# A change to a kernel

A Trainium2 kernel in raw Bass. Each change is traced through the code before it is run; then its result is given, and at the end why.

## The inputs

From the reference program:

~~~python
kernel_name = 'mk_conv_attn_hybrid_d2_conv_nhwc256_r4_900e4d'
~~~

The reference program's inputs, by name, type and shape:

~~~text
x: float32 [16, 56, 56, 64]
L0_conv_gamma: float32 [1, 1, 1, 64]
L0_conv_beta: float32 [1, 1, 1, 64]
L1_attn_gamma: float32 [64]
L1_attn_beta: float32 [64]
L1_ffn_router_w: float32 [8, 64]
L1_ffn_w1: float32 [8, 64, 64]
L1_ffn_b1: float32 [8, 64]
L1_ffn_w2: float32 [8, 64, 64]
L1_ffn_b2: float32 [8, 64]
~~~

## The kernel

This version passes the check below. Parts that the changes do not touch are left out, as marked.

~~~python
import concourse.bass as bass
from concourse import mybir
from contextlib import ExitStack
H = 2
BLK = 64
NB = 7
CH = NB * BLK
TAIL = (NB - 1) * BLK
MOVES = 2 * H
C = 64
WIN = 16
KEYS = BLK + 2 * WIN
E = 8
EM = E + 1
PARTS = 3
CP = 32
M_GROUP = 16
ITERS = 5
EPS_W = 1e-5
EPS_LN = 1e-5
SLOT2 = [0, 1, 0, 1, 0, 1, 2]
SLOT3 = [0, 1, 2, 0, 1, 2, 3]
NX = 4
ROUTE_GEXP = 3
OUTSIDE = 16384.0
def hybrid_kernel(nc, x, g0, b0, g1, b1v, rw, w1, b1, w2, b2, k_eye, k_fold, k_group, k_block, k_band,
                  k_rank, k_sel, out):
    f32, bf16, f32r = mybir.dt.float32, mybir.dt.bfloat16, mybir.dt.float32r
    ALU, ACT, AX = mybir.AluOpType, mybir.ActivationFunctionType, mybir.AxisListType
    IMGS, HH, WW, _ = x.shape
    NP = IMGS // H
    TOK = HH * WW
    CPI = TOK // CH
    G = NP * CPI
    N = IMGS * TOK
    PTOK = H * TOK // 128
    assert CPI == 7 and G % 2 == 0 and NP >= NX and PTOK * 128 == H * TOK
    SCALE = float(C) ** -0.5
    CUT = 2 * C * (PTOK // 8)
    PIECES = [(0, CUT), (CUT, 2 * CUT), (2 * CUT, 3 * CUT), (3 * CUT, PTOK * C)]
# ... lines 41 to 44 left out
    spill = nc.dram_tensor("tn_spill", (G, 128, CH), f32).ap()
    ctx = ExitStack()
    with ctx:
        def sb(name, shape, dt=f32):
            return ctx.enter_context(nc.sbuf_tensor(name, shape, dt))
        def pb(name, shape):
            return ctx.enter_context(nc.psum_tensor(name, shape, f32))
        def sem(name):
            return ctx.enter_context(nc.semaphore(name))
        resid = sb("resid", [128, G * CH])
        comb = sb("comb", [128, G * NB * EM])
        eye = sb("eye", [128, 128])
# ... lines 57 to 59 left out
        outside = sb("outside", [KEYS, 4 * H * BLK], bf16)
        eye_h = sb("eye_h", [128, 128], bf16)
# ... lines 62 to 73 left out
        ARENA = 9016
        arena = sb("arena", [128, ARENA])
        logits = sb("logits", [128, NB * CPI, E])
        def carve(at, shape, dt=f32, rows=128, base=arena, size=ARENA):
            n = 1
            for d in shape:
                n *= d
            cols = n if dt != bf16 else (n + 1) // 2
            assert at[0] + cols <= size, (at, n)
            view = base[0:rows, at[0]:at[0] + cols]
            at[0] += cols
            if dt != f32:
                view = view.bitcast(dt)
            if len(shape) == 2:
                view = view.rearrange("p (a b) -> p a b", a=shape[0])
            if len(shape) == 3:
                view = view.rearrange("p (a b c) -> p a b c", a=shape[0], b=shape[1])
            return view
        x1 = carve([0], [NX, PTOK * C], base=resid, size=G * CH)
        at = [4 * CH]
# ... lines 94 to 114 left out
        gam0 = carve(at, [C], rows=64)
        at = [0]
        x2 = carve(at, [4, CH])
        keys_t = carve(at, [7, CH + 2 * WIN])
        qry = carve(at, [3, NB, H * BLK])
        at = [ARENA - 3 * NB * CPI * E]
        pick = carve(at, [3, NB * CPI * E]).rearrange("p k (t e) -> p k t e", e=E)
        at3 = [0]
# ... lines 123 to 125 left out
        y3 = carve(at3, [CH])
        fin = carve(at3, [2, CH])
# ... lines 128 to 131 left out
        with nc.sbuf_tensor("yb", [128, CPI, NB, C + 1], f32) as yb:
# ... lines 133 to 135 left out
        xt_s = sb("xt_s", [128, CH])
        xn_s = sb("xn_s", [128, NB, C])
        v_s = sb("v_s", [KEYS, NB, H, C + 1])
        prob = sb("prob", [KEYS, NB, H * BLK])
        sq = sb("sq", [128, 2, NB, C + 1])
        t_s = sb("t_s", [128, 3, NB, C])
        tn_s = sb("tn_s", [128, 3, NB, C])
        tnt_s = sb("tnt_s", [128, 3, CH])
        st = sb("st", [128, NB, 6])
        sm = sb("sm", [128, 10, 3, NB])
        top = sb("top", [128, 5, NB * CPI])
        p01 = pb("p01", [128, 2, 512])
        p2 = pb("p2", [128, 512])
        p34 = pb("p34", [128, 2, 512])
        p56 = pb("p56", [128, 2, 512])
# ... lines 151 to 153 left out
        s_zero, s_prep, s_prep_pool = sem("zeroed"), sem("prep_done"), sem("prep_pool")
# ... lines 155 to 157 left out
        s_xt, s_xts, s_y, s_ys, s_yb = sem("xt"), sem("xt_copied"), sem("y"), sem("y_copied"), sem("yb")
        s_v, s_w, s_ln, s_r, s_n = sem("norm_steps"), sem("norm_var"), sem("norm_log"), sem("norm_rsqrt"), sem("norm_newton")
        s_red, s_xn = sem("pv_squares_summed"), sem("xn")
        s_xnt, s_kts, s_xnts = sem("xn_t"), sem("keys_copied"), sem("keys_and_queries_copied")
        s_vt, s_vs, s_s, s_p, s_o = sem("v"), sem("v_copied"), sem("scores"), sem("probs"), sem("pv")
        s_sqy, s_sq, s_t = sem("y_squared"), sem("pv_squared"), sem("t_scaled")
        s_ws, s_wc, s_bc = sem("weight_sums"), sem("weights_centered"), sem("bias_centered")
        s_t2, s_tn, s_mr = sem("t2"), sem("tn"), sem("mean_scaled")
        s_res, s_tnt, s_tnts, s_l, s_ls = sem("resid"), sem("tn_t"), sem("tn_t_copied"), sem("logits"), sem("logits_copied")
        s_sp = [sem(f"spilled{i}") for i in range(3)]
        s_top, s_gap, s_gexp, s_comb = sem("top_steps"), sem("top_gap"), sem("top_exp"), sem("combined")
        s_ti = [sem(f"tn_in{i}") for i in range(2)]
        s_hi, s_lo, s_cs, s_cpt = sem("tn_hi"), sem("tn_lo"), sem("comb_steps"), sem("comb_parts")
        s_ct, s_cts, s_ctd = sem("comb_t"), sem("comb_t_copied"), sem("comb_t_doubled")
        s_h, s_g, s_c, s_gm = sem("hidden"), sem("gelu"), sem("weights_spread"), sem("gated")
        s_l2, s_y3s, s_tt, s_fin = sem("second_layer"), sem("expert_sum_copied"), sem("back_t"), sem("fin")
        s_out = [sem(f"stored{i}") for i in range(2)]
        def wait(eng, s, n):
            if not isinstance(n, int) or n > 0:
                eng.wait_ge(s, n)
        def walk(eng, step, period, chunks, skew, after=lambda c: None):
            assert chunks % period == 0 and skew <= period
            for c in range(period):
                step(c, c, lambda d, c=c: d <= c)
            with eng.Fori(1, chunks // period) as i:
                for c in range(period):
                    step(i * period + c, c, lambda d: True)
            for c in range(skew):
                step(chunks + c, c, lambda d, c=c: d > c)
                after(c)
        def pieces(tokens, g, tile):
            for h in range(H):
                yield (tile[:, 0:TAIL].rearrange("p (b h c) -> p b h c", b=NB // 2, h=H)[:, :, h],
                       tokens[g, 0:TAIL, h].rearrange("(b p) c -> p b c", p=128))
                yield tile[64 * h:64 * h + 64, TAIL:], tokens[g, TAIL:, h]
        def prv(c, d):
            return (c - d) % CPI
        def norms(has):
            lo = 0 if has(0) else 1 if has(3) else 2
            hi = 3 if has(4) else 2 if has(3) else 1
            return lo, hi
        def route_image(g, c):
            im = g // 7 - (1 if c == 6 else 2)
            return im if 0 <= im < NP - 1 and c != 5 else None
        blk = ctx.enter_context(nc.Block())
        @blk.sync
        def _(sp):
            def load(n):
                pieces = PIECES if n in s_x1p else [(0, PTOK * C)]
                for k, (lo, hi) in enumerate(pieces):
                    sp.dma_start(x1[:, n % NX, lo:hi], x_pairs[n][:, lo:hi])\
                      .then_inc(s_x1[n % NX] if k == len(pieces) - 1 else s_x1p[n][k], 16)
            for n in range(NX):
                load(n)
            for dst, src in ((eye[:, :], k_eye), (fold, k_fold), (group, k_group),
                             (block, k_block), (band[:, :], k_band),
                             (rank[:, :], k_rank.partition_broadcast(128)),
                             (gam0, g0.rearrange("a b c d -> (a b c d)").partition_broadcast(64)),
                             (bias_f[:, H * C:H * C + C], b0.rearrange("a b c d -> (a b c d)").partition_broadcast(128)),
                             (gam1[:, :], g1.partition_broadcast(128)),
                             (bet1[:, :], b1v.partition_broadcast(128))):
                sp.dma_start(dst, src).then_inc(s_const, 16)
            sp.wait_ge(s_zero, 1)
            for h in range(H):
                for p in range(PARTS):
                    r = CP * h + E * p
                    sp.dma_start(sel_f[r + p:r + p + E, :], k_sel[r:r + E, :]).then_inc(s_const, 16)
            for n in range(NX, NP):
                sp.wait_ge(s_gram, n + 1 - NX)
                sp.wait_ge(s_colsum, n + 1 - NX)
                load(n)
            def step(g, c, has):
                if has(0):
                    wait(sp, s_xt, g - 2)
                    for tile, tokens in pieces(x_tokens, g, x2[:, SLOT3[c], :]):
                        sp.dma_start(tile, tokens).then_inc(s_x2[c], 16)
            walk(sp, step, 7, G, 0)
            sp.wait_ge(s_xt, G)
            def step3(g, c, has):
                if has(0):
                    wait(sp, s_hi, g - 1)
                    wait(sp, s_lo, g - 1)
                    sp.dma_start(tn_in[:, c, :].rearrange("p (h n) -> p h n", h=H),
                                 spill[g].rearrange("(h p) n -> p h n", h=H)).then_inc(s_ti[c], 16)
                if has(2):
                    wait(sp, s_fin, g - 1)
                    for tile, tokens in pieces(out_tokens, g - 2, fin[:, c, :]):
                        sp.dma_start(tokens, tile).then_inc(s_out[c], 16)
            for c in range(2):
                sp.wait_ge(s_sp[c], 16)
                step3(c, c, lambda d: d == 0)
            for k in range(3):
                spilled = sum(1 for c in range(7) if SLOT2[c] == k) * NP
                sp.wait_ge(s_sp[k], 16 * spilled)
            sp.wait_ge(s_s, G)
            with sp.Fori(1, G // 2) as i:
                for c in range(2):
                    step3(i * 2 + c, c, lambda d: True)
            for c in range(2):
                step3(G + c, c, lambda d: d > 0)
            for c in range(2):
                sp.wait_ge(s_out[c], 16 * MOVES * (G // 2))
        @blk.gpsimd
        def _(pool):
# ... lines 262 to 305 left out
            for p in range(PARTS):
                r = slice(32 * p, 32 * p + 1)
                v.tensor_copy(bet0_rows[r, :].rearrange("p (b c) -> p b c", b=NB),
                              bias_p[r, p, H * C:H * C + C + 1].unsqueeze(1).to_broadcast([1, NB, C + 1])).then_inc(s_prep_pool, 1)
                n += 1
                pool.wait_ge(s_prep_pool, n)
            pool.wait_ge(s_prep, 1)
            v.memset(qry, 0.0)
            v.memset(keys_t[:, 0, 0:WIN], 0.0)
            v.memset(keys_t[:, 6, WIN + CH:], 0.0).then_inc(s_zero, 1)
            def step(g, c, has):
                if has(1):
                    q, cq = g - 1, prv(c, 1)
                    wait(pool, s_xn, g + 1 if has(0) else G)
                    ybc = yb[:, cq, :, 0:C]
                    v.tensor_tensor(ybc, ybc, bet1[:, :].unsqueeze(1).to_broadcast([128, NB, C]), ALU.add).then_inc(s_yb, 1)
                if has(3):
                    q, cq = g - 3, prv(c, 3)
                    sl = SLOT2[cq]
                    wait(pool, s_t, q + 1)
                    wait(pool, s_yb, q + 1)
                    if has(4):
                        wait(pool, s_tn, q)
                    v.tensor_tensor(t_s[:, sl], t_s[:, sl], yb[:, cq, :, 0:C],
                                    ALU.add).then_inc(s_t2, 1)
                if has(4):
                    q, sl = g - 4, SLOT2[prv(c, 4)]
                    wait(pool, s_tn, q + 1)
                    v.tensor_tensor(resid[:, bass.ds(q * CH, CH)], t_s[:, sl].rearrange("p b c -> p (b c)"),
                                    tn_s[:, sl].rearrange("p b c -> p (b c)"), ALU.add).then_inc(s_res, 1)
            def after(c):
                if c == 2:
                    pool.wait_ge(s_s, G)
                    v.memset(ct_s, 0.0)
                    v.memset(cparts, 0.0).then_inc(s_zero, 1)
            walk(pool, step, 7, G, 5, after)
        @blk.scalar
        def _(act):
            a = nc.scalar
            a.preload_act_table_set("natural_log_exp_and_others")
            act.wait_ge(s_wc, 1)
            a.activation(w1_hi[:, :], w1_f, ACT.Copy).then_inc(s_ca, 1)
            act.wait_ge(s_cd, 10)
            a.activation(small1[0:64, 3:4], small1[0:64, 0:1], ACT.Ln).then_inc(s_ca, 1)
# ... lines 350 to 352 left out
            def step(g, c, has):
# ... lines 354 to 366 left out
                if has(0):
# ... lines 368 to 370 left out
                    a.activation(sq[:, 0], y_s, ACT.Square).then_inc(s_sqy, 1)
                    wait(act, s_t2, g - 6)
                    wait(act, s_tn, g - 6)
                    a.activation(yb[:, c], y_s, ACT.Copy).then_inc(s_ys, 1)
                if has(1):
                    q, cq = g - 1, prv(c, 1)
                    wait(act, s_xnt, q + 1)
                    wait(act, s_s, q - 1)
                    if isinstance(q, int) and q == 0:
                        act.wait_ge(s_zero, 2)
                    if cq < 6:
                        a.activation(keys_t[:, cq + 1, 0:WIN], p2[:, CH - WIN:CH], ACT.Copy)
                    if cq > 0:
                        a.activation(keys_t[:, cq - 1, WIN + CH:], p2[:, 0:WIN], ACT.Copy)
                    a.activation(keys_t[:, cq, WIN:WIN + CH], p2[:, 0:CH], ACT.Copy).then_inc(s_kts, 1)
                    for h in range(H):
                        r = slice(64 * h, 64 * h + 64)
                        last = a.activation(qry[r, SLOT2[cq], :, 64 * h:64 * h + 64], p2[r, 0:CH].rearrange("p (b q) -> p b q", b=NB), ACT.Copy)
                    last.then_inc(s_xnts, 1)
                if has(3):
                    q = g - 3
                    wait(act, s_o, q + 1)
# ... lines 393 to 401 left out
                if has(5):
# ... lines 403 to 405 left out
                    if not isinstance(q, int) or q >= 2:
# ... lines 407 to 409 left out
                        wait(act, s_sp[sl], 16 * (image * per + uses))
                    a.activation(tnt_s[:, sl, :], p01[:, 0, 0:CH], ACT.Copy).then_inc(s_tnts, 1)
                    wait(act, s_tnts, q + 1)
                    act.dma_start(spill[q], tnt_s[:, sl, :]).then_inc(s_sp[sl], 16)
                im = image_routed(g, c)
                if c == ROUTE_GEXP and im is not None:
                    wait(act, s_gap, im + 1)
                    a.activation(top[:, 3, :], top[:, 2, :], ACT.Exp).then_inc(s_gexp, 1)
                lo, hi = norms(has)
                if lo < hi:
                    wait(act, s_w, g + 1)
                    a.activation(sm[:, 6, lo:hi, :], sm[:, 4, lo:hi, :], ACT.Ln, scale=1.0 / C).then_inc(s_ln, 1)
                    wait(act, s_ln, g + 1)
                    a.activation(sm[:, 7, lo:hi, :], sm[:, 6, lo:hi, :], ACT.Exp, scale=-0.5).then_inc(s_r, 1)
                if has(2):
                    q = g - 2
                    wait(act, s_s, q + 1)
                    a.activation(prob[:, :, :].rearrange("p b q -> p (b q)"),
                                 p34[0:KEYS].rearrange("p a n -> p (a n)")[:, 0:NB * H * BLK], ACT.Exp, scale=SCALE).then_inc(s_p, 1)
            cur = {}
            def image_routed(g, c):
                return route_image(g, c) if isinstance(g, int) else cur["period"] - (1 if c == 6 else 2)
# ... lines 432 to 438 left out
            def gelu(g, c, j):
                u = g * 4 + j
                wait(act, s_h, u + 1)
                wait(act, s_gm, u - 1)
                a.activation(hid[:, j % 2, :].rearrange("p (h n) -> p h n", h=H),
                             (p34 if j % 2 == 0 else p56)[:, :, 0:CH], ACT.Gelu, bias=b1_s[:, j:j + 1]).then_inc(s_g, 1)
            def double(g, c):
                wait(act, s_cts, g + 1)
                wait(act, s_l2, 4 * (g - 1))
                a.activation(ct_s[H * CP:, c, :], ct_s[0:H * CP, c, :], ACT.Copy).then_inc(s_ctd, 1)
            def high(g, c, n):
                wait(act, s_ti[c], 16 * n)
                wait(act, s_h, 4 * (g - 1))
                a.activation(thl[0:64, c], tn_in[:, c].rearrange("p (h n) -> p h n", h=H), ACT.Copy).then_inc(s_hi, 1)
            def step3(g, c, has, i, first=0):
                if has(0):
                    for j in range(first, 2):
                        gelu(g, c, j)
                if has(1):
                    wait(act, s_l2, 4 * g)
                    wait(act, s_tt, g - 1)
                    a.activation(y3, p2[:, 0:CH], ACT.Copy).then_inc(s_y3s, 1)
                if has(0):
                    if not (isinstance(g, int) and g + 1 >= G):
                        high(g + 1, 1 - c, i + 1 + c)
                    gelu(g, c, 2)
                    gelu(g, c, 3)
                    if not (isinstance(g, int) and g + 1 >= G):
                        double(g + 1, 1 - c)
# ... lines 468 to 491 left out
        def _(dve):
            v = nc.vector
            n_cd = [0]
            def link(ins):
                n_cd[0] += 1
                ins.then_inc(s_cd, 1)
                dve.wait_ge(s_cd, n_cd[0])
# ... lines 499 to 564 left out
            T = NB * CPI
            def route(im, k):
                if k == 12:
                    wait(dve, s_gexp, im + 1)
                else:
                    wait(dve, s_top, im * 17 + (k + 1 if k < 12 else k))
                val = pick[:, 2]
                r = 0 if k < 6 else 1
                def over_e(x):
                    return x.unsqueeze(2).to_broadcast([128, T, E])
                if k in (0, 6):
                    ins = v.tensor_reduce(top[:, r, :], val, AX.X, ALU.max)
                if k in (1, 7):
                    ins = v.tensor_tensor(pick[:, r], val, over_e(top[:, r, :]), ALU.is_equal)
                if k in (2, 8):
                    ins = v.tensor_tensor(pick[:, r], pick[:, r], rank[:, :].unsqueeze(1).to_broadcast([128, T, E]), ALU.mult)
                if k in (3, 9):
                    ins = v.tensor_reduce(top[:, 4, :], pick[:, r], AX.X, ALU.max)
                if k in (4, 10):
                    ins = v.tensor_tensor(pick[:, r], pick[:, r], over_e(top[:, 4, :]), ALU.is_equal)
                if k == 5:
                    ins = v.scalar_tensor_tensor(val, pick[:, 0], -1e30, val, ALU.mult, ALU.add)
                if k == 11:
                    v.tensor_tensor(top[:, 2, :], top[:, 1, :], top[:, 0, :], ALU.subtract).then_inc(s_gap, 1)
                    return
                if k == 12:
                    ins = v.tensor_scalar(top[:, 0, :], top[:, 3, :], 1.0, None, ALU.add)
                if k == 13:
                    ins = v.reciprocal(top[:, 1, :], top[:, 0, :])
                if k == 14:
                    ins = v.tensor_tensor(top[:, 2, :], top[:, 3, :], top[:, 1, :], ALU.mult)
                if k == 15:
                    ins = v.tensor_tensor(pick[:, 0], pick[:, 0], over_e(top[:, 1, :]), ALU.mult)
                if k == 16:
                    ins = v.tensor_tensor(pick[:, 1], pick[:, 1], over_e(top[:, 2, :]), ALU.mult)
                if k == 17:
                    v.tensor_tensor(comb[:, bass.ds(im * (T * EM), T * EM)].rearrange("p (t e) -> p t e", e=EM)[:, :, 0:E],
                                    pick[:, 0], pick[:, 1], ALU.add).then_inc(s_comb, 1)
                    return
                ins.then_inc(s_top, 1)
            def step(g, c, has):
# ... lines 606 to 619 left out
                    last = v.scalar_tensor_tensor(sm[:, 4, 1, :], sq[:, 1, :, C], C * EPS_LN, sm[:, 0, 1, :], ALU.mult, ALU.add)
                if has(4):
                    wait(dve, s_t2, g - 3)
                    for b in range(NB):
                        last = v.bn_stats(st[:, b, :], t_s[:, sl4, b, :])
                    last.then_inc(s_v, 1)
                    wait(dve, s_v, (g - 4) * 3 + 1)
                    v.tensor_tensor(sm[:, 0, 2, :], st[:, :, 1], st[:, :, 4], ALU.add)
                    v.tensor_tensor(sm[:, 1, 2, :], st[:, :, 1], st[:, :, 4], ALU.subtract)
                    v.scalar_tensor_tensor(sm[:, 2, 2, :], st[:, :, 2], C * EPS_LN, st[:, :, 5], ALU.add, ALU.add).then_inc(s_v, 1)
                    wait(dve, s_v, (g - 4) * 3 + 2)
                    v.tensor_tensor(sm[:, 4, 2, :], sm[:, 1, 2, :], sm[:, 1, 2, :], ALU.mult).then_inc(s_v, 1)
                    wait(dve, s_v, (g - 4) * 3 + 3)
                    last = v.scalar_tensor_tensor(sm[:, 4, 2, :], sm[:, 4, 2, :], C / 4.0, sm[:, 2, 2, :], ALU.mult, ALU.add)
# ... lines 634 to 651 left out
                if has(0):
                    wait(dve, s_xnt, g)
                    wait(dve, s_ys, g + 1)
                    last = v.tensor_tensor(xn_s[:, :, :], yb[:, c, :, 0:C],
                                           sm[:, 9, 0, :].unsqueeze(2).to_broadcast([128, NB, C]), ALU.mult)
                    last.then_inc(s_xn, 1)
                if has(3):
                    wait(dve, s_res, g - 4)
                    for b in range(NB):
                        last = v.scalar_tensor_tensor(t_s[:, sl3, b, :], o_s[:, b, 0:C], sm[:, 9, 1, b:b + 1], gam1[:, :],
                                                      ALU.mult, ALU.mult)
                    last.then_inc(s_t, 1)
                if routed is not None:
                    route(im, routed + 2)
                if has(4):
                    wait(dve, s_res, g - 5)
                    wait(dve, s_tnt, g - 5)
                    v.scalar_tensor_tensor(sm[:, 3, 2, :], sm[:, 0, 2, :], -0.5, sm[:, 9, 2, :], ALU.mult, ALU.mult).then_inc(s_mr, 1)
                    v.tensor_tensor(tn_s[:, sl4], t_s[:, sl4], sm[:, 9, 2, :].unsqueeze(2).to_broadcast([128, NB, C]), ALU.mult)
                    wait(dve, s_mr, g - 3)
                    last = v.tensor_tensor(comb[:, bass.ds((g - 4) * (NB * EM), NB * EM)].rearrange("p (b e) -> p b e", e=EM)[:, :, E],
                                           yb[:, prv(c, 4), :, C], sm[:, 3, 2, :], ALU.add)
                    last.then_inc(s_tn, 1)
            cur = {}
            for g in range(14):
# ... lines 677 to 681 left out
            def ct_copy(g, c):
                wait(dve, s_ct, g + 1)
                v.tensor_copy(ct_s[0:H * CP, c, :], p7[0:H * CP, 0:CH]).then_inc(s_cts, 1)
            def low(g, c):
                wait(dve, s_hi, g + 1)
                v.tensor_tensor(thl[64:128, c], tn_in[:, c].rearrange("p (h n) -> p h n", h=H),
                                thl[0:64, c].bitcast(f32), ALU.subtract).then_inc(s_lo, 1)
            def parts_step(g, c, k):
                src = comb[:, bass.ds(g * (NB * EM), NB * EM)].rearrange("p (b e) -> p b e", b=NB)
                parts = cparts[:, c].rearrange("p (b n) -> p b n", b=NB)[:, :, 0:PARTS * EM].rearrange("p b (k e) -> p k b e", k=PARTS)
                if k == 0:
                    wait(dve, s_ct, g - 1)
                    v.tensor_scalar(parts[:, 0], src, 1.0, None, ALU.mult).then_inc(s_cs, 1)
                else:
                    wait(dve, s_cs, g * 4 + k)
                if k == 1:
                    v.tensor_tensor(cr, src, parts[:, 0], ALU.subtract).then_inc(s_cs, 1)
                if k == 2:
                    v.tensor_copy(parts[:, 1], cr).then_inc(s_cs, 1)
                if k == 3:
                    v.tensor_tensor(cf, cr, parts[:, 1], ALU.subtract).then_inc(s_cs, 1)
                if k == 4:
                    v.tensor_copy(parts[:, 2], cf).then_inc(s_cpt, 1)
            def gate(g, c, j):
                u = g * 4 + j
                wait(dve, s_g, u + 1)
                wait(dve, s_c, u + 1)
                wait(dve, s_l2, u - 1)
                v.tensor_tensor(gated[:, j % 2, :].rearrange("p (h n) -> p h n", h=H),
                                hid[:, j % 2, :].rearrange("p (h n) -> p h n", h=H),
                                p01[:, :, 0:CH], ALU.mult).then_inc(s_gm, 1)
            def step3(g, c, has, more=True, routing=((), (), (), ())):
                if has(0):
                    for j in range(4):
                        if more and j < 2:
                            parts_step(g + 1, 1 - c, 2 * j)
                            parts_step(g + 1, 1 - c, 2 * j + 1)
                        if j == 2:
                            if more:
                                parts_step(g + 1, 1 - c, 4)
                                low(g + 1, 1 - c)
                            if has(1):
                                finish(g - 1, 1 - c)
                        if j == 3 and more:
                            ct_copy(g + 1, 1 - c)
                        gate(g, c, j)
                        for k in routing[j]:
                            route(NP - 1, k)
                elif has(1):
                    finish(g - 1, 1 - c)
            def finish(q, cq):
                wait(dve, s_tt, q + 1)
                stored(dve, q, cq)
                v.tensor_tensor(fin[:, cq, :], p7[:, 0:CH], resid[:, bass.ds(q * CH, CH)], ALU.add).then_inc(s_fin, 1)
            def stored(eng, q, cq):
                if isinstance(q, int):
                    wait(eng, s_out[cq], 16 * MOVES * (q // 2))
                else:
                    wait(eng, s_out[cq], 16 * MOVES * cur["fin"])
            for c in range(7):
# ... lines 742 to 744 left out
                if c == 3:
                    dve.wait_ge(s_zero, 3)
                    dve.wait_ge(s_comb, NP - 2)
                    for k in range(5):
                        parts_step(0, 0, k)
                    low(0, 0)
            dve.wait_ge(s_comb, NP - 1)
            dve.wait_ge(s_res, G)
            for g in range(4):
                routing = [(4 * g + j,) for j in range(4)] if g < 3 else [(12, 13), (14, 15), (16,), (17,)]
                step3(g, g % 2, lambda d, g=g: d <= g, routing=routing)
# ... lines 756 to 765 left out
        def _(pe):
            t = nc.tensor
            def flip(dst, src, weights, width=BLK, blocks=range(NB)):
                for b in blocks:
                    for h in range(H):
                        last = t.matmul(dst[64 * h:64 * h + 64, b * width:(b + 1) * width], src[:, b * BLK:(b + 1) * BLK],
                                        weights[:, h * width:(h + 1) * width], start=True, stop=True)
                return last
            def to_paired(dst, src):
                for b in range(NB // 2):
                    t.transpose(dst[:, b * 128:(b + 1) * 128], src[:, b * 128:(b + 1) * 128], eye[:, :])
                return flip(dst, src, eye, blocks=[NB - 1])
            def from_paired(dst, src, weights, width, bias=None):
                alone = bias is None
                if not alone:
                    t.matmul(dst[:, 0:NB * width], ones_h[:, :], bias[:, :], start=True, stop=False)
                for b in range(NB // 2):
                    t.matmul(dst[:, b * 2 * width:(b + 1) * 2 * width], src[:, b * 128:(b + 1) * 128], weights,
                             start=alone, stop=alone)
                for h in range(H):
                    last = t.matmul(dst[64 * h:64 * h + 64, (NB - 1) * width:NB * width], src[:, (NB - 1) * BLK:CH],
                                    weights[:, h * width:(h + 1) * width], start=alone, stop=True)
                return last
# ... lines 789 to 827 left out
            def step(g, c, has):
                if has(0) and not (isinstance(g, int) and g == 0):
                    pe.wait_ge(s_x2[c], 16 * MOVES * ((g // 7 if isinstance(g, int) else cur["i"]) + 1))
                    wait(pe, s_tnts, g - 5)
                    to_paired(p01[:, 0], x2[:, SLOT3[c], :]).then_inc(s_xt, 1)
                if has(6):
                    q, sl = g - 6, SLOT2[prv(c, 6)]
                    wait(pe, s_tnts, q + 1)
                    wait(pe, s_xnts, min(g - 1, G) if isinstance(g, int) else g - 1)
                    wait(pe, s_ls, q)
                    if not isinstance(q, int) or q == 0:
                        wait(pe, s_wc, 1 + H)
                    from_paired(p2[:, CH:], tnt_s[:, sl, :], router[:, :, :].rearrange("p h e -> p (h e)"), E).then_inc(s_l, 1)
                if has(0):
                    if isinstance(g, int) and g == 0:
# ... lines 843 to 847 left out
                if has(1):
                    q = g - 1
                    wait(pe, s_xn, q + 1)
                    wait(pe, s_xnts, q)
                    wait(pe, s_ls, g - 5)
                    to_paired(p2, xn_s[:, :, :].rearrange("p b c -> p (b c)")).then_inc(s_xnt, 1)
                if has(3):
                    q = g - 3
                    wait(pe, s_p, q + 1)
                    wait(pe, s_vs, q + 1)
                    wait(pe, s_t, q)
                    for cell in range(NB):
                        for half in range(2):
                            b, h = (cell // 2 * 2 + half, cell % 2) if cell < NB - 1 else (cell, half)
                            last = t.matmul(p7[64 * half:64 * half + 64, cell * (C + 1):(cell + 1) * (C + 1)],
                                            prob[:, b, 64 * h:64 * h + 64], v_s[:, b, h, :], start=True, stop=True)
                    last.then_inc(s_o, 1)
                if has(2):
                    q, cq = g - 2, prv(c, 2)
                    wait(pe, s_kts, q + 2 if has(1) else q + 1)
                    wait(pe, s_vs, q)
                    for b in range(NB):
                        last = t.transpose(p56[0:KEYS, b // 4, (b % 4) * 128:(b % 4 + 1) * 128],
                                           keys_t[:, cq, b * BLK:b * BLK + KEYS], eye[:, :])
                    last.then_inc(s_vt, 1)
                if has(5):
                    q, sl = g - 5, SLOT2[prv(c, 5)]
                    wait(pe, s_tn, q + 1)
                    if has(0):
                        wait(pe, s_xts, g + 1)
                    else:
                        wait(pe, s_tnts, q)
                    to_paired(p01[:, 0], tn_s[:, sl].rearrange("p b c -> p (b c)")).then_inc(s_tnt, 1)
                if has(2):
                    q, cq = g - 2, prv(c, 2)
                    wait(pe, s_xnts, q + 2 if has(1) else q + 1)
                    wait(pe, s_p, q)
                    for k, blocks in enumerate((range(4), range(4, NB))):
                        t.matmul(p34[0:KEYS, k, 0:128 * len(blocks)], eye_h[0:KEYS, 0:KEYS], outside[:, 0:128 * len(blocks)],
                                 start=True, stop=False)
                        for b in blocks:
                            last = t.matmul(p34[0:KEYS, k, (b % 4) * 128:(b % 4 + 1) * 128],
                                            keys_t[:, cq, b * BLK:b * BLK + KEYS], qry[:, SLOT2[cq], b, :],
                                            start=False, stop=b == blocks[-1])
                    last.then_inc(s_s, 1)
            cur = {}
            for c in range(7):
# ... lines 895 to 899 left out
            def comb_t(g, c):
                wait(pe, s_cpt, g + 1)
                wait(pe, s_fin, g - 1)
                for b in range(NB // 2):
                    t.matmul(p7[0:H * CP, b * 128:(b + 1) * 128], cparts[:, c, 2 * b * CP:2 * (b + 1) * CP], eye_h[:, :],
                             start=True, stop=True)
                for h in range(H):
                    last = t.matmul(p7[CP * h:CP * h + CP, (NB - 1) * BLK:CH], cparts[:, c, (NB - 1) * CP:NB * CP],
                                    eye_h[:, 64 * h:64 * h + 64], start=True, stop=True)
                last.then_inc(s_ct, 1)
            def first_layer(g, c, j):
                u = g * 4 + j
                bank = p34 if j % 2 == 0 else p56
                if j == 0:
                    wait(pe, s_lo, g + 1)
                wait(pe, s_g, u - 1)
                for k, w in enumerate((w1_hi, w1_lo)):
                    for h in range(H):
                        last = t.matmul(bank[:, h, 0:CH], w[:, 128 * j:128 * (j + 1)], thl[:, c, h, :],
                                        start=(k == 0), stop=(k == 1))
                last.then_inc(s_h, 1)
            def spread(g, c, j):
                u = g * 4 + j
                if j == 0:
                    wait(pe, s_ctd, g + 1)
                wait(pe, s_gm, u)
                for h in range(H):
                    last = t.matmul(p01[:, h, 0:CH], selector[:, (4 * h + j) * 128:(4 * h + j + 1) * 128],
                                    ct_s[:, c, :], start=True, stop=True)
                last.then_inc(s_c, 1)
# ... lines 930 to 942 left out
            def back(g, more):
                wait(pe, s_y3s, g + 1)
                wait(pe, s_cts, g + 2 if more else g + 1)
                wait(pe, s_fin, g)
                to_paired(p7, y3).then_inc(s_tt, 1)
            def step3(g, c, has, more=True, first=0):
                for j in range(4):
                    if has(0) and j >= first:
                        first_layer(g, c, j)
                    if j == 3 and has(0) and more:
                        comb_t(g + 1, 1 - c)
                    if j < 2:
                        if has(1):
                            second_layer(g - 1, 1 - c, j + 2)
                    else:
                        if j == 2 and has(1):
                            back(g - 1, has(0))
                        if has(0):
                            second_layer(g, c, j - 2)
                    if has(0):
                        spread(g, c, j)
            for c in range(7):
                step(G + c, c, lambda d, c=c: d > c)
                if c == 4:
# ... lines 967 to 971 left out
                    first_layer(0, 0, 1)
            pe.wait_ge(s_tnts, G)
            pe.wait_ge(s_ys, G)
            pe.wait_ge(s_ls, G)
            pe.wait_ge(s_xnts, G)
            step3(0, 0, lambda d: d <= 0, first=2)
            step3(1, 1, lambda d: d <= 1)
            with pe.Fori(1, G // 2 - 1) as i:
# ... lines 980 to 984 left out
_INS = ['x', 'L0_conv_gamma', 'L0_conv_beta', 'L1_attn_gamma', 'L1_attn_beta', 'L1_ffn_router_w', 'L1_ffn_w1',
        'L1_ffn_b1', 'L1_ffn_w2', 'L1_ffn_b2']
def _constants(n_tokens):
# ... lines 988 to 991 left out
    block = np.tile(grp * f((1.0 - EPS_W) / (n_tokens - 1.0)), (2, 1))
# ... lines 993 to 999 left out
    return {"eye": np.eye(128, dtype=f), "fold": np.tile(eye64, (2, 2)), "group": grp, "block": block,
            "band": band, "rank": np.arange(E, 0, -1).astype(f), "sel": sel.reshape(128, -1)}
def kernel(**inputs):
# ... lines 1003 to 1011 left out
    for name, a in named.items():
        a = _np.ascontiguousarray(a)
        arrays[f"in_{name}_dram"] = a
        args.append(nc.dram_tensor(f"in_{name}_dram", a.shape, _mybir.dt.from_np(a.dtype), kind="ExternalInput").ap())
    args.append(nc.dram_tensor("out_0_dram", shape, _mybir.dt.float32, kind="ExternalOutput").ap())
# ... lines 1017 to 1020 left out
~~~

## The check

Each version is built for the chip and then run in the instruction-level simulator with its race detector on. The run must end, and the outputs must be finite and agree with the reference within bounds. A version can fail by a data race, a semaphore race, a deadlock, NaN or inf, wrong values, a read of memory that it has not written, or a refusal by the build. The simulator fills memory that was never written with NaN and refuses most reads of bytes that still belong to an earlier tile.

## Change 1, to the kernel above

~~~diff
--- before.py
+++ after.py
@@ -115,8 +115,7 @@
         gam0 = carve(at, [C], rows=64)
         at = [0]
         x2 = carve(at, [4, CH])
-        keys_t = carve(at, [7, CH + 2 * WIN])
-        qry = carve(at, [3, NB, H * BLK])
+        keys_t = carve(at, [WIN + CPI * CH + WIN])
         at = [ARENA - 3 * NB * CPI * E]
         pick = carve(at, [3, NB * CPI * E]).rearrange("p k (t e) -> p k t e", e=E)
         at3 = [0]
@@ -136,7 +135,7 @@
         xt_s = sb("xt_s", [128, CH])
         xn_s = sb("xn_s", [128, NB, C])
         v_s = sb("v_s", [KEYS, NB, H, C + 1])
-        prob = sb("prob", [KEYS, NB, H * BLK])
+        prob = sb("prob", [KEYS, H, CH])
         sq = sb("sq", [128, 2, NB, C + 1])
         t_s = sb("t_s", [128, 3, NB, C])
         tn_s = sb("tn_s", [128, 3, NB, C])
@@ -144,6 +143,7 @@
         st = sb("st", [128, NB, 6])
         sm = sb("sm", [128, 10, 3, NB])
         top = sb("top", [128, 5, NB * CPI])
+        tn_rows = t_s[:, 0:2, :, :].rearrange("p k b c -> p k (b c)")
         p01 = pb("p01", [128, 2, 512])
         p2 = pb("p2", [128, 512])
         p34 = pb("p34", [128, 2, 512])
@@ -158,15 +158,16 @@
         s_xt, s_xts, s_y, s_ys, s_yb = sem("xt"), sem("xt_copied"), sem("y"), sem("y_copied"), sem("yb")
         s_v, s_w, s_ln, s_r, s_n = sem("norm_steps"), sem("norm_var"), sem("norm_log"), sem("norm_rsqrt"), sem("norm_newton")
         s_red, s_xn = sem("pv_squares_summed"), sem("xn")
-        s_xnt, s_kts, s_xnts = sem("xn_t"), sem("keys_copied"), sem("keys_and_queries_copied")
+        s_xnt, s_kts = sem("xn_t"), sem("keys_copied")
         s_vt, s_vs, s_s, s_p, s_o = sem("v"), sem("v_copied"), sem("scores"), sem("probs"), sem("pv")
         s_sqy, s_sq, s_t = sem("y_squared"), sem("pv_squared"), sem("t_scaled")
         s_ws, s_wc, s_bc = sem("weight_sums"), sem("weights_centered"), sem("bias_centered")
         s_t2, s_tn, s_mr = sem("t2"), sem("tn"), sem("mean_scaled")
-        s_res, s_tnt, s_tnts, s_l, s_ls = sem("resid"), sem("tn_t"), sem("tn_t_copied"), sem("logits"), sem("logits_copied")
+        s_tnt, s_tnts, s_l, s_ls = sem("tn_t"), sem("tn_t_copied"), sem("logits"), sem("logits_copied")
         s_sp = [sem(f"spilled{i}") for i in range(3)]
         s_top, s_gap, s_gexp, s_comb = sem("top_steps"), sem("top_gap"), sem("top_exp"), sem("combined")
         s_ti = [sem(f"tn_in{i}") for i in range(2)]
+        s_tr = [sem(f"tn_rows_in{i}") for i in range(2)]
         s_hi, s_lo, s_cs, s_cpt = sem("tn_hi"), sem("tn_lo"), sem("comb_steps"), sem("comb_parts")
         s_ct, s_cts, s_ctd = sem("comb_t"), sem("comb_t_copied"), sem("comb_t_doubled")
         s_h, s_g, s_c, s_gm = sem("hidden"), sem("gelu"), sem("weights_spread"), sem("gated")
@@ -233,12 +234,17 @@
                         sp.dma_start(tile, tokens).then_inc(s_x2[c], 16)
             walk(sp, step, 7, G, 0)
             sp.wait_ge(s_xt, G)
+            def rows(g, c):
+                wait(sp, s_y3s, g - 1)
+                sp.dma_start(tn_rows[:, c, :], spill[g]).then_inc(s_tr[c], 16)
             def step3(g, c, has):
                 if has(0):
                     wait(sp, s_hi, g - 1)
                     wait(sp, s_lo, g - 1)
                     sp.dma_start(tn_in[:, c, :].rearrange("p (h n) -> p h n", h=H),
                                  spill[g].rearrange("(h p) n -> p h n", h=H)).then_inc(s_ti[c], 16)
+                    if not isinstance(g, int):
+                        rows(g, c)
                 if has(2):
                     wait(sp, s_fin, g - 1)
                     for tile, tokens in pieces(out_tokens, g - 2, fin[:, c, :]):
@@ -250,6 +256,9 @@
                 spilled = sum(1 for c in range(7) if SLOT2[c] == k) * NP
                 sp.wait_ge(s_sp[k], 16 * spilled)
             sp.wait_ge(s_s, G)
+            sp.wait_ge(s_t2, G)
+            for c in range(2):
+                rows(c, c)
             with sp.Fori(1, G // 2) as i:
                 for c in range(2):
                     step3(i * 2 + c, c, lambda d: True)
@@ -310,9 +319,8 @@
                 n += 1
                 pool.wait_ge(s_prep_pool, n)
             pool.wait_ge(s_prep, 1)
-            v.memset(qry, 0.0)
-            v.memset(keys_t[:, 0, 0:WIN], 0.0)
-            v.memset(keys_t[:, 6, WIN + CH:], 0.0).then_inc(s_zero, 1)
+            v.memset(keys_t[:, 0:WIN], 0.0)
+            v.memset(keys_t[:, WIN + CPI * CH:], 0.0).then_inc(s_zero, 1)
             def step(g, c, has):
                 if has(1):
                     q, cq = g - 1, prv(c, 1)
@@ -326,19 +334,14 @@
                     wait(pool, s_yb, q + 1)
                     if has(4):
                         wait(pool, s_tn, q)
-                    v.tensor_tensor(t_s[:, sl], t_s[:, sl], yb[:, cq, :, 0:C],
-                                    ALU.add).then_inc(s_t2, 1)
-                if has(4):
-                    q, sl = g - 4, SLOT2[prv(c, 4)]
-                    wait(pool, s_tn, q + 1)
-                    v.tensor_tensor(resid[:, bass.ds(q * CH, CH)], t_s[:, sl].rearrange("p b c -> p (b c)"),
-                                    tn_s[:, sl].rearrange("p b c -> p (b c)"), ALU.add).then_inc(s_res, 1)
+                    v.tensor_tensor(resid[:, bass.ds(q * CH, CH)].rearrange("p (b c) -> p b c", b=NB), t_s[:, sl],
+                                    yb[:, cq, :, 0:C], ALU.add).then_inc(s_t2, 1)
             def after(c):
                 if c == 2:
                     pool.wait_ge(s_s, G)
                     v.memset(ct_s, 0.0)
                     v.memset(cparts, 0.0).then_inc(s_zero, 1)
-            walk(pool, step, 7, G, 5, after)
+            walk(pool, step, 7, G, 4, after)
         @blk.scalar
         def _(act):
             a = nc.scalar
@@ -376,17 +379,7 @@
                     q, cq = g - 1, prv(c, 1)
                     wait(act, s_xnt, q + 1)
                     wait(act, s_s, q - 1)
-                    if isinstance(q, int) and q == 0:
-                        act.wait_ge(s_zero, 2)
-                    if cq < 6:
-                        a.activation(keys_t[:, cq + 1, 0:WIN], p2[:, CH - WIN:CH], ACT.Copy)
-                    if cq > 0:
-                        a.activation(keys_t[:, cq - 1, WIN + CH:], p2[:, 0:WIN], ACT.Copy)
-                    a.activation(keys_t[:, cq, WIN:WIN + CH], p2[:, 0:CH], ACT.Copy).then_inc(s_kts, 1)
-                    for h in range(H):
-                        r = slice(64 * h, 64 * h + 64)
-                        last = a.activation(qry[r, SLOT2[cq], :, 64 * h:64 * h + 64], p2[r, 0:CH].rearrange("p (b q) -> p b q", b=NB), ACT.Copy)
-                    last.then_inc(s_xnts, 1)
+                    a.activation(keys_t[:, WIN + cq * CH:WIN + (cq + 1) * CH], p2[:, 0:CH], ACT.Copy).then_inc(s_kts, 1)
                 if has(3):
                     q = g - 3
                     wait(act, s_o, q + 1)
@@ -415,17 +408,16 @@
                 if c == ROUTE_GEXP and im is not None:
                     wait(act, s_gap, im + 1)
                     a.activation(top[:, 3, :], top[:, 2, :], ACT.Exp).then_inc(s_gexp, 1)
+                if has(2):
+                    q = g - 2
+                    wait(act, s_s, q + 1)
+                    a.activation(prob[:, :, :], p34[0:KEYS, :, 0:CH], ACT.Exp, scale=SCALE).then_inc(s_p, 1)
                 lo, hi = norms(has)
                 if lo < hi:
                     wait(act, s_w, g + 1)
                     a.activation(sm[:, 6, lo:hi, :], sm[:, 4, lo:hi, :], ACT.Ln, scale=1.0 / C).then_inc(s_ln, 1)
                     wait(act, s_ln, g + 1)
                     a.activation(sm[:, 7, lo:hi, :], sm[:, 6, lo:hi, :], ACT.Exp, scale=-0.5).then_inc(s_r, 1)
-                if has(2):
-                    q = g - 2
-                    wait(act, s_s, q + 1)
-                    a.activation(prob[:, :, :].rearrange("p b q -> p (b q)"),
-                                 p34[0:KEYS].rearrange("p a n -> p (a n)")[:, 0:NB * H * BLK], ACT.Exp, scale=SCALE).then_inc(s_p, 1)
             cur = {}
             def image_routed(g, c):
                 return route_image(g, c) if isinstance(g, int) else cur["period"] - (1 if c == 6 else 2)
@@ -454,10 +446,6 @@
                 if has(0):
                     for j in range(first, 2):
                         gelu(g, c, j)
-                if has(1):
-                    wait(act, s_l2, 4 * g)
-                    wait(act, s_tt, g - 1)
-                    a.activation(y3, p2[:, 0:CH], ACT.Copy).then_inc(s_y3s, 1)
                 if has(0):
                     if not (isinstance(g, int) and g + 1 >= G):
                         high(g + 1, 1 - c, i + 1 + c)
@@ -620,8 +608,9 @@
                     last = v.scalar_tensor_tensor(sm[:, 4, 1, :], sq[:, 1, :, C], C * EPS_LN, sm[:, 0, 1, :], ALU.mult, ALU.add)
                 if has(4):
                     wait(dve, s_t2, g - 3)
+                    t4 = resid[:, bass.ds((g - 4) * CH, CH)].rearrange("p (b c) -> p b c", b=NB)
                     for b in range(NB):
-                        last = v.bn_stats(st[:, b, :], t_s[:, sl4, b, :])
+                        last = v.bn_stats(st[:, b, :], t4[:, b, :])
                     last.then_inc(s_v, 1)
                     wait(dve, s_v, (g - 4) * 3 + 1)
                     v.tensor_tensor(sm[:, 0, 2, :], st[:, :, 1], st[:, :, 4], ALU.add)
@@ -656,7 +645,7 @@
                                            sm[:, 9, 0, :].unsqueeze(2).to_broadcast([128, NB, C]), ALU.mult)
                     last.then_inc(s_xn, 1)
                 if has(3):
-                    wait(dve, s_res, g - 4)
+                    wait(dve, s_t2, g - 4)
                     for b in range(NB):
                         last = v.scalar_tensor_tensor(t_s[:, sl3, b, :], o_s[:, b, 0:C], sm[:, 9, 1, b:b + 1], gam1[:, :],
                                                       ALU.mult, ALU.mult)
@@ -664,10 +653,9 @@
                 if routed is not None:
                     route(im, routed + 2)
                 if has(4):
-                    wait(dve, s_res, g - 5)
                     wait(dve, s_tnt, g - 5)
                     v.scalar_tensor_tensor(sm[:, 3, 2, :], sm[:, 0, 2, :], -0.5, sm[:, 9, 2, :], ALU.mult, ALU.mult).then_inc(s_mr, 1)
-                    v.tensor_tensor(tn_s[:, sl4], t_s[:, sl4], sm[:, 9, 2, :].unsqueeze(2).to_broadcast([128, NB, C]), ALU.mult)
+                    v.tensor_tensor(tn_s[:, sl4], t4, sm[:, 9, 2, :].unsqueeze(2).to_broadcast([128, NB, C]), ALU.mult)
                     wait(dve, s_mr, g - 3)
                     last = v.tensor_tensor(comb[:, bass.ds((g - 4) * (NB * EM), NB * EM)].rearrange("p (b e) -> p b e", e=EM)[:, :, E],
                                            yb[:, prv(c, 4), :, C], sm[:, 3, 2, :], ALU.add)
@@ -724,11 +712,22 @@
                                 finish(g - 1, 1 - c)
                         if j == 3 and more:
                             ct_copy(g + 1, 1 - c)
+                        if j == 1 and has(1):
+                            together(g - 1, 1 - c)
                         gate(g, c, j)
                         for k in routing[j]:
                             route(NP - 1, k)
                 elif has(1):
+                    together(g - 1, 1 - c)
                     finish(g - 1, 1 - c)
+            def together(q, cq):
+                wait(dve, s_l2, 4 * q + 4)
+                wait(dve, s_tt, q)
+                if isinstance(q, int):
+                    wait(dve, s_tr[cq], 16 * (q // 2 + 1))
+                else:
+                    wait(dve, s_tr[cq], 16 * (cur["fin"] + 1))
+                v.tensor_tensor(y3, p2[:, 0:CH], tn_rows[:, cq, :], ALU.add).then_inc(s_y3s, 1)
             def finish(q, cq):
                 wait(dve, s_tt, q + 1)
                 stored(dve, q, cq)
@@ -749,7 +748,7 @@
                         parts_step(0, 0, k)
                     low(0, 0)
             dve.wait_ge(s_comb, NP - 1)
-            dve.wait_ge(s_res, G)
+            dve.wait_ge(s_t2, G)
             for g in range(4):
                 routing = [(4 * g + j,) for j in range(4)] if g < 3 else [(12, 13), (14, 15), (16,), (17,)]
                 step3(g, g % 2, lambda d, g=g: d <= g, routing=routing)
@@ -833,7 +832,7 @@
                 if has(6):
                     q, sl = g - 6, SLOT2[prv(c, 6)]
                     wait(pe, s_tnts, q + 1)
-                    wait(pe, s_xnts, min(g - 1, G) if isinstance(g, int) else g - 1)
+                    wait(pe, s_kts, min(g - 1, G) if isinstance(g, int) else g - 1)
                     wait(pe, s_ls, q)
                     if not isinstance(q, int) or q == 0:
                         wait(pe, s_wc, 1 + H)
@@ -848,7 +847,7 @@
                 if has(1):
                     q = g - 1
                     wait(pe, s_xn, q + 1)
-                    wait(pe, s_xnts, q)
+                    wait(pe, s_kts, q)
                     wait(pe, s_ls, g - 5)
                     to_paired(p2, xn_s[:, :, :].rearrange("p b c -> p (b c)")).then_inc(s_xnt, 1)
                 if has(3):
@@ -860,15 +859,18 @@
                         for half in range(2):
                             b, h = (cell // 2 * 2 + half, cell % 2) if cell < NB - 1 else (cell, half)
                             last = t.matmul(p7[64 * half:64 * half + 64, cell * (C + 1):(cell + 1) * (C + 1)],
-                                            prob[:, b, 64 * h:64 * h + 64], v_s[:, b, h, :], start=True, stop=True)
+                                            prob[:, h, b * BLK:(b + 1) * BLK], v_s[:, b, h, :], start=True, stop=True)
                     last.then_inc(s_o, 1)
                 if has(2):
                     q, cq = g - 2, prv(c, 2)
                     wait(pe, s_kts, q + 2 if has(1) else q + 1)
                     wait(pe, s_vs, q)
+                    if isinstance(q, int) and q == 0:
+                        pe.wait_ge(s_zero, 2)
                     for b in range(NB):
+                        at_b = cq * CH + b * BLK
                         last = t.transpose(p56[0:KEYS, b // 4, (b % 4) * 128:(b % 4 + 1) * 128],
-                                           keys_t[:, cq, b * BLK:b * BLK + KEYS], eye[:, :])
+                                           keys_t[:, at_b:at_b + KEYS], eye[:, :])
                     last.then_inc(s_vt, 1)
                 if has(5):
                     q, sl = g - 5, SLOT2[prv(c, 5)]
@@ -880,15 +882,16 @@
                     to_paired(p01[:, 0], tn_s[:, sl].rearrange("p b c -> p (b c)")).then_inc(s_tnt, 1)
                 if has(2):
                     q, cq = g - 2, prv(c, 2)
-                    wait(pe, s_xnts, q + 2 if has(1) else q + 1)
+                    wait(pe, s_kts, q + 2 if has(1) else q + 1)
                     wait(pe, s_p, q)
-                    for k, blocks in enumerate((range(4), range(4, NB))):
-                        t.matmul(p34[0:KEYS, k, 0:128 * len(blocks)], eye_h[0:KEYS, 0:KEYS], outside[:, 0:128 * len(blocks)],
-                                 start=True, stop=False)
-                        for b in blocks:
-                            last = t.matmul(p34[0:KEYS, k, (b % 4) * 128:(b % 4 + 1) * 128],
-                                            keys_t[:, cq, b * BLK:b * BLK + KEYS], qry[:, SLOT2[cq], b, :],
-                                            start=False, stop=b == blocks[-1])
+                    for h in range(H):
+                        t.matmul(p34[0:KEYS, h, 0:CH], eye_h[0:KEYS, 0:KEYS], outside[:, 0:CH], start=True, stop=False)
+                    for b in range(NB):
+                        at_b = cq * CH + b * BLK
+                        for h in range(H):
+                            r = slice(64 * h, 64 * h + 64)
+                            last = t.matmul(p34[0:KEYS, h, b * BLK:(b + 1) * BLK], keys_t[r, at_b:at_b + KEYS],
+                                            keys_t[r, at_b + WIN:at_b + WIN + BLK], start=False, stop=b == NB - 1)
                     last.then_inc(s_s, 1)
             cur = {}
             for c in range(7):
@@ -973,7 +976,7 @@
             pe.wait_ge(s_tnts, G)
             pe.wait_ge(s_ys, G)
             pe.wait_ge(s_ls, G)
-            pe.wait_ge(s_xnts, G)
+            pe.wait_ge(s_kts, G)
             step3(0, 0, lambda d: d <= 0, first=2)
             step3(1, 1, lambda d: d <= 1)
             with pe.Fori(1, G // 2 - 1) as i:
~~~

### Trace

1. Hunks in order.
 - `keys_t` becomes one strip of WIN + 7·CH + WIN = 3168 columns, and `qry` goes.
 - `prob` becomes `[KEYS, H, CH]`.
 - `tn_rows` is a view of `t_s` slots 0 and 1.
 - `s_xnts` and `s_res` go, and `s_tr[2]` comes.
 - SP gains `rows`, which loads `spill[g]` into `tn_rows`, plus a wait on `s_t2` at G.
 - Pool memsets only the two pads, t2 lands in `resid`, the t+tn add goes, and the skew is 4.
 - Act does one keys copy, loses `s_zero` 2, runs the prob exp before the norm ops, and loses the y3 copy.
 - DVE reads t from `resid` (`t4`), waits on `s_t2` in place of `s_res`, and gains `together`.
 - PE waits on `s_kts` for `s_xnts` and on `s_zero` 2 before its first keys transpose. Scores use 64-row operands per head into `p34` bank h.

2. Space and bounds. `keys_t` starts at 1792 and ends at 4960, inside the old 1792..7840, and `pick` still starts at 7840. The last key read is cq=6, b=6: `at_b` = 2688+384 = 3072, ending at 3168, exactly the strip's end. `prob` keeps 896 columns.

3. Is each halo right? Block b of chunk cq reads from cq·448 + 64b. The chunk's data starts at column 16, so the read covers tokens from 16 before the block to 16 after it. For cq=0 the left 16 are the zero pad; for cq=6 the right 16 are columns 3152..3167, also pad. For cq=3, b=6 the right 16 are the start of chunk 4. PE waits `s_kts` at q+2, which includes chunk q+1. In the tail, q=G-1 waits G and has the pad. Values match the old copies.

4. Could Act overwrite keys still being read? Writing chunk q waits `s_s` ≥ q-1, so scores through q-2 are finished. The old bytes of that slot belong to q-7, last read by q-6. At the wrap, q=7 writes columns 16..463 while scores(6) read 2688..3167, which are disjoint. PE completes matmuls in program order, so `s_s` covers the transposes too.

5. Does losing `act.wait_ge(s_zero, 2)` expose setup tiles or pads? The pads are disjoint from Act's writes, and their reader PE now waits for 2 before its first transpose. For setup data under the strip, Act waits `s_xnt` 1, which needs `xn` from DVE, issued after DVE's setup, and y(0) from PE. y(0) uses `bet0_rows`, written by Pool's last setup copies. The PE lines that wait for that copy are left out. Every printed link makes the first keys write later than setup.

6. Scores. Old: contraction over 128 rows with the other head's rows zero. New: rows 64h..64h+63 only, the same sum. Each bank h gets `outside[:, 0:CH]` with start=True over 96 partitions and 448 columns, then seven accumulating blocks at b·64. No second start clears the bank. Could two row tiles write one bank together? Rows 0..63 write only bank 0 and rows 64..127 only bank 1, so the rule in the Trainium skill, "PSUM — Partial Sum Buffer", that different row tiles must not write one bank at once is kept between them. The mask matmul uses 96 rows from row 0, overlapping row groups of both; its mode is not the 64-row one. The mask must repeat every 64 columns; its fill is left out, but the old use over (h, q) needed the same mask for both heads.

7. `prob`. Exp writes `[96, 2, 448]` from `p34[0:KEYS, :, 0:CH]`, and PV reads `prob[:, h, b*BLK:...]`, which is consistent. Overwriting: exp(g-2) waits `s_s` g-1, issued by PE after PV(g-3), the last reader. Does the earlier position deadlock? Scores(g-2) need `s_kts` g, given earlier in Act's step g, and `s_p` g-2 from Act's step g-1. The PE work before them was already awaited by Act (`s_xnt`, `s_o`, `s_tnt`) before the norm ops; the waits on DVE there reach only its step g-1 or things Act already required. No cycle appears.

8. `t_s` slots. DVE writing chunk q=g-3 waits `s_t2` ≥ g-4, so chunks through q-2 are read. SLOT2 reuses a slot after 2 chunks at the nearest, so that suffices. `tn_s` chunk q=g-4 waits `s_tnt` g-5, covering q-2; Pool no longer reads it. `bn_stats` waits `s_t2` g-3, so `resid` chunk g-4 is written. Skew 4 reaches g=G+2 for has(3), the last t2, and `after(2)` still runs.

9. `rows`. The first two loads follow `s_t2` ≥ G, after the last `t_s` read, and the spill semaphores at full count. In the loop g=2i+c starts at 2: `s_y3s` ≥ 1 means `together(0)` has read slot 0. At g=G-1 it needs G-2, freeing slot 1. Each slot has one DMA in flight, because `together` waits 16·(q//2+1) first: 16 for q=0, 32 for q=2. In the loop `cur["fin"]` stands for q//2 in `stored`, giving the same count. The static SP calls skip `rows`, and no chunk loads twice.

10. `together`. `s_l2` 4q+4 means all four second-layer parts are in `p2`, and `s_tt` q means `back(q-1)` finished reading `y3`. One PSUM input and one SBUF input are legal on VectorE. PE reaches part 3 of chunk g-1 at j=1 of step g; it needs gates of g-1 and, through spread(g,0), gate (g-1,3), never gate (g,1). So DVE's wait before gate(g,1) is met. PE's `back` then waits `s_y3s` g before `second_layer(g, 0)` rewrites `p2`. SP stalled in `rows(g)` needs `together(g-2)`, whose data is already loaded, so no cycle forms.

11. Result algebra. Formerly resid = t+tn plus the transposed expert sum; now resid = t, and tn is added in channel layout before `to_paired(p7, y3)`. The spill holds `to_paired(tn)`, partitions 64h+c by token, the layout of `p2`. `back` returns both to token layout, including the flipped tail. The sum is equal up to rounding.

12. `p2` between keys and logits: with one reading copy, `s_kts` covers what `s_xnts` did for has(6), has(1) and the wait at G. Semaphore totals are unchanged.

13. Weighing. No fault was found. The riskiest new access is the DMA into `t_s` slots as `tn_rows`, closed by `sp.wait_ge(s_t2, G)` and `wait(sp, s_y3s, g - 1)`. Remaining doubt lies in the unseen setup wait for the first keys write and in the 64-row score matmuls. The forecast is a pass.

Verdict before the run: it passes the check (chance of passing: 85 in 100).

### Result

The version passed the check. It also gave the right result on a Trainium2 chip.

## Why change 1 passed

A near version deadlocked:

~~~text
DeadlockException: Deadlock detected!
simulate(): machine quiescent with 6 timeline(s) still parked — deadlock:
  Core 0: SP waits for DVE, DVE waits for SP.
  The program has branches, so an instruction said to be still to come may never run.
  Core 0: SP is stuck at I-5607 (FusedRegOps, just before kernel.py:251): fin (Sem184) is 0 and must be >= 1. DVE I-3355 (TensorTensor, kernel.py:731) would add 1, but comes 6 instructions after I-3343, where DVE is stuck; 7 more instructions would add to it.
[cut]
~~~

From that version to this one:

~~~diff
--- before.py
+++ after.py
@@ -235,4 +235,7 @@
             walk(sp, step, 7, G, 0)
             sp.wait_ge(s_xt, G)
+            def rows(g, c):
+                wait(sp, s_y3s, g - 1)
+                sp.dma_start(tn_rows[:, c, :], spill[g]).then_inc(s_tr[c], 16)
             def step3(g, c, has):
                 if has(0):
@@ -241,9 +244,6 @@
                     sp.dma_start(tn_in[:, c, :].rearrange("p (h n) -> p h n", h=H),
                                  spill[g].rearrange("(h p) n -> p h n", h=H)).then_inc(s_ti[c], 16)
-                if has(1):
-                    if isinstance(g, int) and g == 1:
-                        sp.wait_ge(s_t2, G)
-                    wait(sp, s_y3s, g - 2)
-                    sp.dma_start(tn_rows[:, 1 - c, :], spill[g - 1]).then_inc(s_tr[1 - c], 16)
+                    if not isinstance(g, int):
+                        rows(g, c)
                 if has(2):
                     wait(sp, s_fin, g - 1)
@@ -257,9 +257,12 @@
                 sp.wait_ge(s_sp[k], 16 * spilled)
             sp.wait_ge(s_s, G)
+            sp.wait_ge(s_t2, G)
+            for c in range(2):
+                rows(c, c)
             with sp.Fori(1, G // 2) as i:
                 for c in range(2):
                     step3(i * 2 + c, c, lambda d: True)
             for c in range(2):
-                step3(G + c, c, lambda d, c=c: d > c)
+                step3(G + c, c, lambda d: d > 0)
             for c in range(2):
                 sp.wait_ge(s_out[c], 16 * MOVES * (G // 2))
~~~

The easiest place to break was the supply of `tn_rows` to `together`. DVE cannot add chunk 0 until `wait(dve, s_tr[cq], 16 * (q // 2 + 1))` sees 16 on `s_tr[0]`, and `finish(0)` comes after that add on the same engine.

This version closes it ahead of the loop: `for c in range(2): rows(c, c)` issues the loads of chunks 0 and 1. Each later load `rows(g, c)` waits only for `s_y3s` at g-1, so for a `together(g-2)` whose rows were issued earlier.

The near version put the load under `if has(1)`. The prologue calls `step3(c, c, lambda d: d == 0)`, so `has(1)` is false at g=1 and chunk 0 was never loaded, nor was `s_t2` awaited. At g=2 SP loads chunk 1 into slot 1, then waits `s_fin` at 1. The first increment of `s_tr[0]` stands at g=3, behind that wait.

The message matches: SP stuck with `fin` 0 needing 1, and DVE stuck at I-3343, 6 instructions before I-3355, which would add 1. The printed part does not name DVE's semaphore, but it says that DVE waits for SP, and by the code the first such wait that SP cannot meet is the one on `s_tr[0]`. The deciding rule is from the code: an in-order engine cannot supply an increment placed behind a wait that needs it.

The trace in hindsight. Step 9 decided it: the first two `rows` loads precede the loop, and at g=2 `s_y3s` ≥ 1 frees slot 0. Step 10 adds that `together(g-2)` has its data already requested, which is exactly what the near version lacked. Step 5 rested on left-out PE lines for the first keys write, step 6 on the left-out fill of `outside`, and step 9 on the left-out setting of `cur["fin"]`. The pass in the simulator and the right result on the chip show no failure from these; the chip result also speaks for the 64-row score matmuls left in doubt in step 13.

To carry over. When a load is moved into a software-pipelined step guarded by `has(d)`, run the prologue's own `has` by hand and check that every chunk's load is issued before the issuing queue waits on a result that needs it.
